# A change to a kernel

A Trainium2 kernel in raw Bass for eight cores. Each change is traced through the code before it is run; then its result is given, and at the end why.

## The inputs

The reference program's inputs, by name, type and shape, before any split over the cores:

~~~text
x: float32 [4, 512, 512]
ctx_1024: float32 [4, 512, 256]
fside_BxSx2_0: float32 [4, 512, 2]
L0_xattn_Wq: float32 [512, 512]
L0_xattn_Wkv: float32 [256, 1024]
L0_xattn_Wout: float32 [512, 512]
L0_xattn_bout: float32 [512]
L0_ffn_w1: float32 [2048, 512]
L0_ffn_w2: float32 [512, 2048]
L0_ffn_gamma: float32 [512]
~~~

## The kernel

This version passes the check below. Parts that the changes do not touch are left out, as marked.

~~~python
from contextlib import ExitStack
import math
import numpy as np
import concourse.bass as bass
from concourse import mybir
F32 = mybir.dt.float32
BF16 = mybir.dt.bfloat16
ALU = mybir.AluOpType
ACT = mybir.ActivationFunctionType
AX = mybir.AxisListType
CORES = 8
P = 128
B, N, DIM = 4, 512, 512
CTX = 256
HEADS, HD = 32, 16
HIDDEN = 2048
SHARES = CORES // B
KEYS = N
QUERIES = N // SHARES
SPAN = KEYS + QUERIES
KT, QT = KEYS // P, QUERIES // P
TILES = KT + QT
CH, CCH, HCH = DIM // P, CTX // P, HIDDEN // P
HPC = P // HD
GH = 4
GROUPS = HEADS // GH
SLOTS = GROUPS
PARTS, TERMS = 3, 6
Q_PART, K_PART = (0, 0, 0, 1, 1, 2), (0, 1, 2, 0, 1, 0)
ROWS = TERMS * HD
MROWS = 2 * GH
TWO_ONES = float(np.array([0x3F803F80], np.uint32).view(np.float32)[0])
A_TILES = GH * QT
PAIRED = 2
OCH = (GROUPS - PAIRED) // 2
COMPACT = 2
COMPACT_COLS = 2 * GH * QUERIES // P
W_LOADS = tuple(range(0, 8193, 1024)), (0, 2048, 5120, 8192)
SUM_PIECE = 1024
SUM_PIECES = CH * HIDDEN // SUM_PIECE
SUM1_SLOTS = {2: 3, 4: 4, 7: 5, 9: 6, 11: 7}
SUM2_SLOTS = {14: 0, 18: 1, 22: 5, 25: 6}
VECTOR_SUMS = (2, 3, 4, 7)
TOTAL_GROUP = 3
POOL_SECOND = 2
SIGNED = SUM_PIECES - POOL_SECOND
START_FILLERS = 11
QUARTERS = 4
QUARTER = HIDDEN // QUARTERS
QUANTIZED = ({"vector": (0,), "gpsimd": (1, 2, 3)}, {"vector": (0, 1), "gpsimd": (2, 3)})
SCALE = 1.0 / math.sqrt(HD)
FREQS = [float(np.float32(10000.0) ** np.float32(-i / 4)) for i in range(4)]
ROUND = 12582912.0
TWO_PI_HI = 6.28125
TWO_PI_LO = 2 * math.pi - TWO_PI_HI
PI_F32 = 3.1415925
LN_EPS = 1e-5
RMS_EPS = 1e-6
class Room:
    def __init__(self, free):
        self.free, self.at = free, 0
    def take(self, *shape):
        size = math.prod(shape)
        piece = self.free[:, self.at:self.at + size]
        self.at += size
        if len(shape) == 1:
            return piece
        names = "abcd"[:len(shape)]
        return piece.rearrange(f"p ({' '.join(names)}) -> p {' '.join(names)}", **dict(zip(names, shape)))
def build(nc, A):
    out_dram = nc.dram_tensor("out_dram", (OCH, 2 * GH, 2, HD, QUERIES), F32, kind="Internal").ap()
    inverse_dram = nc.dram_tensor("inverse_dram", (COMPACT, 2 * GH, QUERIES), F32, kind="Internal").ap()
    with ExitStack() as ctx:
        sb = lambda name, shape, dt=F32: ctx.enter_context(nc.sbuf_tensor(name, shape, dt))
        ps = lambda name, banks=1: ctx.enter_context(nc.psum_tensor(name, [P, banks * 512], F32))
        sem = nc.alloc_semaphore
        ident = sb("ident", [P, P])
        ident_bf = sb("ident_bf", [P, P], BF16)
        ones = sb("ones", [P, P])
        minus_half = sb("minus_half", [P, 1])
        minus_round = sb("minus_round", [P, 1])
        x_in = sb("x_in", [P, QT, DIM])
        w_raw = sb("w_raw", [P, 2, CH * HIDDEN])
        tern = sb("tern", [P, 2, CH * HIDDEN], BF16)
        shift = sb("shift", [P, PAIRED, P])
        row_picks = sb("row_picks", [P, GH, PAIRED])
        own_rows = sb("own_rows", [P, PAIRED])
        table_warmer = sb("table_warmer", [P, 2])
        wout = sb("wout", [P, OCH, DIM])
        wout_last = sb("wout_last", [P, DIM])
        o_last = sb("o_last", [P, QUERIES])
        inv_last = sb("inv_last", [P, QUERIES])
        q_t = sb("q_t", [P, SLOTS, GH, QUERIES], BF16)
        k_t = sb("k_t", [P, SLOTS, GH, KEYS], BF16)
        v = sb("v", [P, KT, HEADS, 2 * HD])
        weights = sb("weights", [P, KT, GH * QUERIES])
        selector = sb("selector", [P, GH])
        neg_max = sb("neg_max", [P, GROUPS, A_TILES, 2])
        neg_rest = sb("neg_rest", [P, A_TILES])
        neg_parts = sb("neg_parts", [P, GROUPS, QT, GH, 2], BF16)
        o_sb = sb("o_sb", [P, 3, QUERIES])
        filler = o_sb[:, 2, :].bitcast(BF16)
        o_t = sb("o_t", [P, OCH, QUERIES])
        sums_t = sb("sums_t", [P, OCH, QUERIES])
        compact = sb("compact", [P, COMPACT, COMPACT_COLS])
        stats = sb("stats", [P, QT, 6])
        mean_var = sb("mean_var", [P, QT, 2])
        var_eps = sb("var_eps", [P, QT])
        rstd = sb("rstd", [P, QT])
        bias = sb("bias", [P, DIM])
        gamma = sb("gamma", [P, DIM])
        h_largest = sb("h_largest", [P, QT, QUARTERS])
        w_sums1 = sb("w_sums1", [P, SUM_PIECES])
# ... lines 114 to 133 left out
        trig_t = table_room.take(2, SPAN)
        roped = Room(w_raw[:, 1, W_LOADS[1][1]:])
        parts = roped.take(2 * PARTS * SPAN // 2).bitcast(BF16).rearrange("p (u r t) -> p u r t", u=2, r=PARTS)
        rot = roped.take(3, SPAN)
        rot_b = roped.take(2, SPAN)
        rot_of = [rot[:, (0, 1, 0, 2)[c], :] for c in range(CH)]
        late = Room(w_raw[:, :, :].rearrange("p m c -> p (m c)"))
        stats3 = late.take(QT, 6)
        mean_var3 = late.take(QT, 2)
        power_in = late.take(QT)
        norm = late.take(QT)
        biggest = late.take(QT)
        limit = late.take(QT)
        floor = late.take(QT)
        to_int = late.take(QT)
        from_int = late.take(QT)
        h_biggest = late.take(QT)
        h_limit = late.take(QT)
        h_inv = late.take(QT)
        h_from_int = late.take(QT)
        x1 = late.take(QT, DIM)
        centered = late.take(QT, DIM)
        hidden = late.take(QT, HIDDEN)
        q_int = late.take(QT * DIM // 2).bitcast(BF16).rearrange("p (n c) -> p n c", n=QT)
        q_int_t = late.take(QT * DIM // 2).bitcast(BF16).rearrange("p (n c t) -> p n c t", n=QT, c=CH)
        h_int = late.take(QT * HIDDEN // 2).bitcast(BF16).rearrange("p (n c) -> p n c", n=QT)
        h_int_t = late.take(QT * HIDDEN // 2).bitcast(BF16).rearrange("p (n c t) -> p n c t", n=QT, c=HCH)
        y = late.take(QT, DIM)
        ps_a = [ps("ps_a0"), ps("ps_a1")]
        ps_b = [ps("ps_b0", 2), ps("ps_b1", 2)]
        ps_t = ps("ps_t")
        ps_o = ps("ps_o")
        pos_landed, ctx_landed, x_landed = sem("pos_landed"), sem("ctx_landed"), sem("x_landed")
        wk_landed, wq_landed = [[sem(f"{name}_landed{c}") for c in range(CH - 1)] for name in ("wk", "wq")]
        wv_landed, wout_landed, const_landed, gamma_landed = sem("wv_landed"), sem("wout_landed"), sem("const_landed"), sem("gamma_landed")
        w_landed = [[sem(f"w_landed{m}_{c}") for c in range(len(W_LOADS[m]) - 1)] for m in range(2)]
        pool_step, consts_made, chain = sem("pool_step"), sem("consts_made"), sem("chain")
        angles_done, sines, trig_spread, trig_turned, tables = sem("angles_done"), sem("sines"), sem("trig_spread"), sem("trig_turned"), sem("tables")
        var_done, rstd_done, xn_done, xn_turned, xt_done = sem("var_done"), sem("rstd_done"), sem("xn_done"), sem("xn_turned"), sem("xt_done")
        k_done, q_done, v_done, v_copied = sem("k_done"), sem("q_done"), sem("v_done"), sem("v_copied")
        k_roped, q_roped, added = sem("k_roped"), sem("q_roped"), sem("added")
        first_added, first_high, first_rest, first_mid, first_low = [[sem(f"{name}_{of}") for of in ("keys", "queries")]
                                                                     for name in ("first_added", "first_high", "first_rest", "first_mid", "first_low")]
# ... lines 177 to 187 left out
        b_done, exp_done, pv_done, o_copied = sem("b_done"), sem("exp_done"), sem("pv_done"), sem("o_copied")
        o_stored = [sem(f"o_stored{g}") for g in range(GROUPS)]
        o_landed = [sem(f"o_landed{c}") for c in range(OCH)]
        sums_landed, inverse_stored = [[sem(f"{name}{c}") for c in range(COMPACT)] for name in ("sums_landed", "inverse_stored")]
        compact_inverted = sem("compact_inverted")
        inverted, scaled, shift_made, sums_moved = sem("inverted"), sem("scaled"), sem("shift_made"), sem("sums_moved")
        inverted_last, scaled_last = sem("inverted_last"), sem("scaled_last")
        paired_masked, outputs_joined = sem("paired_masked"), sem("outputs_joined")
        rows_picked, rows_known = sem("rows_picked"), sem("rows_known")
        bias_added, wo_done, x1_copied, power_ready, powered = sem("bias_added"), sem("wo_done"), sem("x1_copied"), sem("power_ready"), sem("powered")
        centered_done, q_rounded, q_made, q_turned, q_copied = sem("centered_done"), sem("q_rounded"), sem("q_made"), sem("q_turned"), sem("q_copied")
        q_scaled, from_int_made, least_set = sem("q_scaled"), sem("from_int_made"), sem("least_set")
        h_done, gelu_done, h_scaled = sem("h_done"), sem("gelu_done"), sem("h_scaled")
        h_rounded = {engine: sem(f"h_rounded_{engine}") for engine in ("vector", "gpsimd")}
        h_made = [[sem(f"h_made{n}_{part}") for part in range(QUARTERS)] for n in range(QT)]
        h_turned, h_copied = sem("h_turned"), sem("h_copied")
        y_summed, y_done, y_stored = sem("y_summed"), sem("y_done"), sem("y_stored")
        term_rows = lambda term: slice(term, ROWS, TERMS)
        CHUNK_MOVED = 16 * 2 * TERMS
        v_bank = lambda kt: ps_t if kt == 0 else ps_o
        h_bank = lambda n, part: (ps_o, ps_t)[part % 2][:, 0:QUARTER // 2] if n == 0 else ps_b[part // 2][:, part % 2 * QUARTER:part % 2 * QUARTER + QUARTER // 2]
        quarters_by = lambda engine, n, part: sum(len(QUANTIZED[m][engine]) for m in range(n)) + QUANTIZED[n][engine].index(part) + 1
        xt_bank = lambda n: (ps_t[:, :], ps_b[1][:, KEYS:KEYS + DIM])[n]
        with nc.Block() as block:
            @block.sync
            def _(sp):
                def move_keys(c, part):
                    for term in range(TERMS):
                        if K_PART[term] == part:
                            sp.dma_start(k_t[term_rows(term), 2 * c:2 * c + 2, :, :].rearrange("d g h t -> d (g h) t"),
                                         parts[:, c % 2, part, 0:KEYS]).then_inc(qk_landed[c], 16)
                def move_queries(c, part):
                    for term in range(TERMS):
                        if Q_PART[term] == part:
                            sp.dma_start(q_t[term_rows(term), 2 * c:2 * c + 2, :, :].rearrange("d g h t -> d (g h) t"),
                                         parts[:, c % 2, part, KEYS:SPAN]).then_inc(qk_landed[c], 16)
                def load_projections(first, end):
                    for to, name, landed in ((wk, "wk", wk_landed), (wq, "wq", wq_landed)):
                        sp.dma_start(to[:, first:end, :, :], A[name][first:end].rearrange("c p i m -> p c i m")).then_inc(landed[first], 16)
                def copy_selectors(half):
                    first, end = ((1, GROUPS // 2), (GROUPS // 2, GROUPS))[half]
                    sp.wait_ge(first_selector, 1)
                    sp.dma_start(k_t[ROWS:ROWS + MROWS, first:end, :, :].rearrange("p s h k -> p s (h k)"),
                                 k_t[ROWS:ROWS + MROWS, 0, :, :].rearrange("p h k -> p (h k)").unsqueeze(1).broadcast_to([MROWS, end - first, GH * KEYS])
                                 ).then_inc(selectors[half], 16)
                def move_first(k, part):
                    sp.wait_ge((first_high, first_mid, first_low)[part][k], 1)
                    (move_keys, move_queries)[k](0, part)
                def move_part(c, part):
                    if part == 0:
                        sp.wait_ge(high_done, c)
                    elif part == 1:
                        sp.wait_ge(mid_done, c)
                    else:
                        sp.wait_ge(low_done[c], 1)
                    move_keys(c, part)
                    move_queries(c, part)
                def load_w(m, c):
                    first, end = W_LOADS[m][c], W_LOADS[m][c + 1]
                    at = P * (m * CH * HIDDEN + first)
                    sp.dma_start(w_raw[:, m, first:end], A["w"][at:at + P * (end - first)].rearrange("(p k) -> p k", p=P)).then_inc(w_landed[m][c], 16)
                def store_out(g):
                    sp.wait_ge(o_copied, g + 1)
                    sp.dma_start(out_dram[g // 2, GH * (g % 2):GH * (g % 2) + GH].rearrange("h e d t -> (h e d) t"), o_sb[:, g % 3, :]).then_inc(o_stored[g], 16)
                def load_sums(c):
                    for g in (2 * c, 2 * c + 1):
                        sp.wait_ge(o_stored[g], 16)
                    sp.dma_start(compact[:, c, :], out_dram[c, :, 1, 0, :].rearrange("h (a b) -> h a b", b=COMPACT_COLS)).then_inc(sums_landed[c], 16)
                    sp.dma_start(o_t[:, c, :], out_dram[c, :, 0, :, :]).then_inc(o_landed[c], 16)
                def store_inverse(c):
                    sp.wait_ge(compact_inverted, c + 1)
                    sp.dma_start(inverse_dram[c].rearrange("h (a b) -> (h a) b", b=COMPACT_COLS), compact[:, c, :]).then_inc(inverse_stored[c], 16)
                def spread_inverse(c):
                    sp.wait_ge(inverse_stored[c], 16)
                    sp.dma_start(sums_t[:, c, :], inverse_dram[c].unsqueeze(1).broadcast_to([2 * GH, HD, QUERIES])).then_inc(o_landed[c], 16)
                def load_out(c):
                    for g in (2 * c, 2 * c + 1):
                        sp.wait_ge(o_stored[g], 16)
                    for e, to in ((0, o_t), (1, sums_t)):
                        sp.dma_start(to[:, c, :], out_dram[c, :, e, :, :]).then_inc(o_landed[c], 16)
# ... lines 268 to 300 left out
                store_out(1)
                sp.dma_start(gamma[:, :], A["gamma"].partition_broadcast(P)).then_inc(gamma_landed, 16)
                store_out(2)
                load_sums(0)
# ... lines 305 to 320 left out
            def _(pe):
                def fill(bank):
                    pe.matmul(bank, filler[:, 0:P], filler[:, :], start=True, stop=True)
                def project_k(c):
                    if c == 0:
                        pe.wait_ge(ctx_landed, 16)
                    if c < CH - 1:
                        pe.wait_ge(wk_landed[c], 16)
                    if c >= 2:
                        pe.wait_ge(k_roped, c - 1)
                    for cc in range(CCH):
                        mm = pe.matmul(ps_b[c % 2][:, 0:KEYS], wk[:, c, cc, :], ctx_t[:, cc, :], start=(cc == 0), stop=(cc == CCH - 1))
                    mm.then_inc(k_done, 1)
                def project_q(c, rows=range(CH)):
                    if c == 0:
                        pe.wait_ge(xt_done, QT)
                    if c < CH - 1:
                        pe.wait_ge(wq_landed[c], 16)
                    if c >= 2:
                        pe.wait_ge(q_roped, c - 1)
                    for cc in rows:
                        mm = pe.matmul(ps_b[c % 2][:, KEYS:SPAN], wq[:, c, cc, :], x_t[:, cc, :], start=(cc == 0), stop=(cc == CH - 1))
                    if cc == CH - 1:
                        mm.then_inc(q_done, 1)
# ... lines 345 to 356 left out
                def turn_tables():
                    pe.wait_ge(consts_made, 1)
                    pe.wait_ge(trig_spread, 4)
                    for k in range(2):
                        for t in range(TILES):
                            to = ps_a[k][:, bass.ts(t, P)] if t < KT else ps_o[:, bass.ts(QT * k + t - KT, P)]
                            tr = pe.transpose(to, spread_trig[:, k, t, :], ident[:, :])
                    tr.then_inc(trig_turned, 1)
                def turn_x(n):
                    pe.wait_ge(xn_done, n + 1)
                    for c in range(CH):
                        tr = pe.transpose(xt_bank(n)[:, bass.ts(c, P)], xn[:, n, bass.ts(c, P)], ident[:, :])
                    tr.then_inc(xn_turned, 1)
                def logits_a(g, n):
                    if n == 0:
                        pe.wait_ge(qk_landed[g // 2], CHUNK_MOVED)
                    k = A_TILES * g + n
                    if k == 0:
                        pe.wait_ge(tables, 2)
                    if k >= 2:
                        pe.wait_ge(a_taken, k - 1)
                    h, t = n // QT, n % QT
                    pe.matmul(ps_a[k % 2][:, :], q_t[0:ROWS, g % SLOTS, h, bass.ts(t, P)], k_t[0:ROWS, g % SLOTS, h, :],
                              start=True, stop=True).then_inc(a_done, 1)
# ... lines 381 to 412 left out
                def values(g, kt):
                    if g == 0 and kt == 0:
                        pe.wait_ge(v_ones, 1)
                        pe.wait_ge(v_copied, KT)
                    if kt == 0 and g > 0:
                        pe.wait_ge(o_copied, g)
                    pe.wait_ge(exp_done, KT * g + kt + 1)
                    columns = v[:, kt, :, :].rearrange("p h d -> p (h d)")
                    for h in range(GH):
                        at = 2 * HD * (GH * g + h) - (HD if g == GROUPS - 1 else 0)
                        mm = pe.matmul(ps_o[bass.ts(h, 32), 0:QUERIES], columns[:, at:at + 2 * HD], weights[:, kt, bass.ts(h, QUERIES)],
                                       start=(kt == 0), stop=(kt == KT - 1), skip_group_check=True)
                    mm.then_inc(pv_done, 1)
                def move_sums(g):
                    which = g - (GROUPS - PAIRED)
                    if which == 0:
                        pe.wait_ge(shift_made, 1 + PAIRED)
                        pe.wait_ge(w_scaled, 2)
                    pe.wait_ge(o_copied, g + 1)
                    pe.matmul(ps_t[:, 0:QUERIES], shift[:, which, :], o_sb[:, g % 3, :], start=(which == 0), stop=(which == PAIRED - 1)).then_inc(sums_moved, 1)
                def sum_weights(m):
                    pe.wait_ge(w_total_in, m + 1)
                    pe.wait_ge(neg_copied, (TOTAL_GROUP + 1, GROUPS)[m])
                    pe.matmul(ps_t[:, 256 + m:257 + m], ones[:, :], w_sum[:, m:m + 1], start=True, stop=True, skip_group_check=True).then_inc(w_total, 1)
                def add_residual(n):
                    if n == 0:
                        pe.wait_ge(a_taken, A_TILES * GROUPS)
                    pe.wait_ge(bias_added, n + 1)
                    pe.matmul(ps_a[n][:, :], ident[:, :], x_in[:, n, :], start=True, stop=False)
                def project_out(n, c):
                    if n == 0 and c == 0:
                        pe.wait_ge(wout_landed, 32)
                    pe.wait_ge(scaled, c + 1)
                    pe.matmul(ps_a[n][:, :], o_t[:, c, bass.ts(n, P)], wout[:, c, :], start=False, stop=False)
                def project_last(n):
                    pe.wait_ge(scaled_last, n + 1)
                    pe.matmul(ps_a[n][:, :], o_last[:, bass.ts(n, P)], wout_last[:, :], start=False, stop=True).then_inc(wo_done, 1)
                def turn_q(n):
                    pe.wait_ge(q_made, n + 1)
                    rows = (ps_t, ps_o)[n][:, 0:DIM // 2].bitcast(BF16)
                    if n == 0:
                        pe.wait_ge(scaled_last, QT)
                    for c in range(CH):
                        tr = pe.transpose(rows[:, bass.ts(c, P)], q_int[:, n, bass.ts(c, P)], ident_bf[:, :])
                    tr.then_inc(q_turned, 1)
                def first_layer(n, part):
                    if n == 0 and part == 0:
                        pe.wait_ge(cut_made, SUM_PIECES)
                        pe.wait_ge(exp_done, KT * GROUPS)
                    pe.wait_ge(q_copied, n + 1)
                    if n > 0:
                        pe.wait_ge(gelu_done, QUARTERS * (n - 1) + part + 1)
# ... lines 465 to 469 left out
                def turn_h(n, part):
# ... lines 471 to 473 left out
                    elif part < 2:
                        pe.wait_ge(q_copied, QT)
                    else:
                        pe.wait_ge(h_copied, part - 1)
# ... lines 478 to 542 left out
                for g in range(1, GROUPS):
                    for kt in range(KT):
                        ahead, quarter = divmod(KT * g + 6 + kt, KT)
                        if ahead < GROUPS:
                            logits_a(ahead, 2 * quarter)
                        if (g, kt) != (1, 0):
                            logits_b(g, kt)
                        if ahead < GROUPS:
                            logits_a(ahead, 2 * quarter + 1)
                        if kt == 2 and g + 1 < GROUPS:
                            turn_max(g + 1)
                        if kt == 1 and g == TOTAL_GROUP:
                            sum_weights(0)
                        if kt == 1 and g == GROUPS - 1:
                            sum_weights(1)
                        if kt < 2 and g > 1:
                            values(g - 1, kt + 2)
                        if kt >= 2:
                            values(g, kt - 2)
                        if g == GROUPS - 2 and kt == 2:
                            add_residual(0)
                values(GROUPS - 1, KT - 2)
                move_sums(GROUPS - 2)
                values(GROUPS - 1, KT - 1)
                move_sums(GROUPS - 1)
                project_out(0, 0)
                project_out(0, 1)
                project_out(0, 2)
                project_last(0)
                add_residual(1)
                for c in range(OCH):
                    project_out(1, c)
                project_last(1)
                turn_q(0)
                for part in range(QUARTERS):
                    if part == QUARTERS - 1:
                        turn_q(1)
                    first_layer(0, part)
                for part in range(QUARTERS):
                    if part == QUARTERS - 1:
                        turn_h(0, 0)
                    first_layer(1, part)
                turn_h(0, 1)
                parts_of = [(n, part) for n in range(QT) for part in range(QUARTERS)]
                for at, (n, part) in enumerate(parts_of):
                    second_layer(n, part, range(1))
                    if 1 < at + 1 < len(parts_of):
# ... lines 590 to 592 left out
            def _(act):
                def sum_piece(c):
                    if c * SUM_PIECE in W_LOADS[0]:
                        act.wait_ge(w_landed[0][W_LOADS[0].index(c * SUM_PIECE)], 16)
                    if c > 0:
                        act.wait_ge(w_summed1, c)
                    act.activation(junk[:, 0:SUM_PIECE], w_raw[:, 0, bass.ts(c, SUM_PIECE)], ACT.Abs, accum_out=w_sums1[:, c:c + 1]).then_inc(w_summed1, 1)
                def sum_second(c):
                    act.wait_ge(w_landed[1][sum(c * SUM_PIECE >= end for end in W_LOADS[1][1:])], 16)
                    at = list(SUM2_SLOTS.values()).index(c)
                    if at == 0:
                        act.wait_ge(w_summed1, SUM_PIECES)
                    else:
                        act.wait_ge(w_summed2, at)
                    act.activation(junk[:, 0:SUM_PIECE], w_raw[:, 1, bass.ts(c, SUM_PIECE)], ACT.Abs, accum_out=w_sums2[:, c:c + 1]).then_inc(w_summed2, 1)
                def sign_piece(c):
                    act.wait_ge(w_rounded, SUM_PIECES + c - POOL_SECOND + 1)
                    cols = bass.ts(c, SUM_PIECE)
                    act.activation(tern[:, 1, cols], w_raw[:, 1, cols], ACT.Sign, bias=minus_round[:, 0:1]).then_inc(signs_made, 1)
                def copy_xt(n):
                    act.wait_ge(xn_turned, n + 1)
                    act.activation(x_t[:, :, bass.ts(n, P)], xt_bank(n).rearrange("p (c t) -> p c t", t=P), ACT.Copy).then_inc(xt_done, 1)
                def copy_v(kt):
                    act.wait_ge(v_done, kt + 1)
                    act.activation(v[:, kt, :, 0:HD], v_bank(kt)[:, :].rearrange("p (h d) -> p h d", d=HD), ACT.Copy).then_inc(v_copied, 1)
                def first_parts(k, cols, part):
                    act.wait_ge((first_added, first_rest)[part][k], 1)
                    act.activation(parts[:, 0, part, cols], rot[:, 0, cols], ACT.Copy).then_inc((first_high, first_mid)[part][k], 1)
                def high_second():
                    act.wait_ge(added, 1)
                    act.activation(parts[:, 1, 0, :], rot_of[1], ACT.Copy).then_inc(high_done, 1)
                def middle_second():
                    act.wait_ge(rest_done[1], 1)
                    act.activation(parts[:, 1, 1, :], rot_of[1], ACT.Copy).then_inc(mid_done, 1)
                def copy_max(g):
                    act.wait_ge(neg_turned, g + 1)
                    rows = ps_t[ROWS:ROWS + MROWS, 0:QUERIES // 2].bitcast(BF16)
                    act.activation(q_t[ROWS:ROWS + MROWS, g, :, :], rows.unsqueeze(1).broadcast_to([MROWS, GH, QUERIES]), ACT.Copy).then_inc(neg_copied, 1)
                def copy_out(g):
                    act.wait_ge(pv_done, KT * (g + 1))
                    if g >= 3:
                        act.wait_ge(o_stored[g - 3], 16)
                    act.activation(o_sb[:, g % 3, :], ps_o[:, 0:QUERIES], ACT.Copy).then_inc(o_copied, 1)
                def exponent(g, kt):
                    act.wait_ge(b_done, KT * g + kt + 1)
                    if g == 0 and kt == 2:
                        act.wait_ge(q_roped, CH)
                    if g > 0:
                        act.wait_ge(pv_done, KT * (g - 1) + kt + 1)
                    act.activation(weights[:, kt, :], ps_b[kt % 2][:, :], ACT.Exp, scale=SCALE).then_inc(exp_done, 1)
                def copy_q(n):
                    act.wait_ge(q_turned, n + 1)
                    act.activation(q_int_t[:, n, :, :].rearrange("p c t -> p (c t)"), (ps_t, ps_o)[n][:, 0:DIM // 2].bitcast(BF16), ACT.Copy).then_inc(q_copied, 1)
                def gelu(n, part):
                    act.wait_ge(h_done, QUARTERS * n + part + 1)
                    act.wait_ge(from_int_made, n + 1)
                    act.activation(hidden[:, n, bass.ts(part, QUARTER)], ps_b[part // 2][:, bass.ts(part % 2, QUARTER)], ACT.Gelu, scale=from_int[:, n:n + 1]).then_inc(gelu_done, 1)
                def copy_x1(n):
                    act.wait_ge(centered_done, n + 1)
                    act.activation(x1[:, n, :], ps_a[n][:, :], ACT.Copy).then_inc(x1_copied, 1)
                def copy_h(n, part):
                    act.wait_ge(h_turned, QUARTERS * n + part + 1)
                    act.activation(h_int_t[:, n, bass.ts(part, QUARTER // P), :].rearrange("p c t -> p (c t)"), h_bank(n, part).bitcast(BF16), ACT.Copy).then_inc(h_copied, 1)
# ... lines 656 to 662 left out
                for k in range(2):
                    act.activation(trig_t[:, k, 0:KEYS], ps_a[k][:, :], ACT.Copy).then_inc(tables, 1)
                act.activation(trig_t[:, :, KEYS:SPAN], ps_o[:, :].rearrange("p (k t) -> p k t", k=2), ACT.Copy).then_inc(tables, 1)
                for n in range(QT):
                    copy_xt(n)
# ... lines 668 to 718 left out
            def _(dve):
                count = [0]
                def chained(ins):
                    count[0] += 1
                    ins.then_inc(chain, 1)
                    dve.wait_ge(chain, count[0])
                flat = lambda t: t.rearrange("p a t f -> p (a t f)")
                def angles():
# ... lines 727 to 737 left out
                    chained(dve.scalar_tensor_tensor(flat(angle), flat(turns), -TWO_PI_LO, flat(angle), ALU.mult, ALU.add))
                    dve.tensor_scalar(flat(angle), flat(angle), PI_F32, -PI_F32, ALU.min, ALU.max).then_inc(angles_done, 1)
                def spread_tables():
                    dve.wait_ge(sines, 1)
                    rows = spread_trig.rearrange("p k t (e f h) -> p k t e f h", e=2, h=HPC)
                    for k in range(2):
                        for e in range(2):
                            dve.tensor_scalar(rows[:, k, :, e, :, :], trig[:, k, :, :].unsqueeze(3).broadcast_to([P, TILES, 8, HPC]),
                                              -1.0 if (k, e) == (0, 0) else 1.0, None, ALU.mult).then_inc(trig_spread, 1)
                def layernorm_stats(n):
                    dve.wait_ge(x_landed, 16)
                    chained(dve.bn_stats(stats[:, n, :], x_in[:, n, :]))
                    chained(dve.bn_aggr(mean_var[:, n, :], stats[:, n, :]))
                    dve.tensor_scalar(var_eps[:, n:n + 1], mean_var[:, n, 1:2], LN_EPS, None, ALU.add).then_inc(var_done, 1)
                def layernorm(n):
                    dve.wait_ge(rstd_done, n + 1)
                    dve.tensor_scalar(xn[:, n, :], x_in[:, n, :], mean_var[:, n, 0:1], rstd[:, n:n + 1], ALU.subtract, ALU.mult).then_inc(xn_done, 1)
                def rotate(c, at, width, source_done, done):
                    u, cols = c % 2, slice(at, at + width)
                    dve.wait_ge(source_done, c + 1)
                    dve.tensor_tensor(rot_of[c][:, cols], ps_b[u][:, cols], trig_t[:, 1, cols], ALU.mult)
                    for e in range(2):
                        to, other = slice(64 * e, 64 * e + 64), slice(64 - 64 * e, 128 - 64 * e)
                        ins = dve.tensor_tensor(rot_b[to, u, cols], ps_b[u][other, cols], trig_t[to, 0, cols], ALU.mult)
                    ins.then_inc(done, 1)
                def rotate_k(c):
                    if c == 2:
                        for of in range(2):
                            dve.wait_ge(first_low[of], 1)
                    if c == 3:
                        dve.wait_ge(added, 1)
                    rotate(c, 0, KEYS, k_done, k_roped)
                def rotate_q(c):
                    rotate(c, KEYS, QUERIES, q_done, q_roped)
                def first_sum(k, cols):
                    dve.wait_ge((k_roped, q_roped)[k], 1)
                    dve.tensor_tensor(rot[:, 0, cols], rot[:, 0, cols], rot_b[:, 0, cols], ALU.add).then_inc(first_added[k], 1)
                def first_remainder():
                    dve.wait_ge(first_high[0], 1)
                    dve.tensor_tensor(rot[:, 0, 0:KEYS], rot[:, 0, 0:KEYS], parts[:, 0, 0, 0:KEYS], ALU.subtract).then_inc(first_rest[0], 1)
                def first_lowest():
                    dve.wait_ge(first_mid[0], 1)
                    dve.tensor_tensor(parts[:, 0, 2, 0:KEYS], rot[:, 0, 0:KEYS], parts[:, 0, 1, 0:KEYS], ALU.subtract).then_inc(first_low[0], 1)
                def take_max(g, n):
                    k = A_TILES * g + n
                    dve.wait_ge(a_done, k + 1)
                    dve.tensor_reduce(neg_max[:, g, n, 0:1], ps_a[k % 2][:, :], AX.X, ALU.max, negate=True).then_inc(a_taken, 1)
                def maxima(g, e):
                    return neg_max[:, g, :, e].rearrange("p (h t) -> p h t", h=GH)
                def max_part(g, e):
                    return neg_parts[:, g, :, :, e].rearrange("p t h -> p h t")
                def split_high(g):
                    dve.wait_ge(a_taken, A_TILES * (g + 1))
                    dve.tensor_reduce(max_part(g, 0), maxima(g, 0).unsqueeze(3), AX.X, ALU.max).then_inc(neg_high, 1)
                def split_low(g):
                    dve.wait_ge(neg_high, 3 * g + 1)
                    dve.tensor_reduce(maxima(g, 1), max_part(g, 0).unsqueeze(3), AX.X, ALU.max, negate=True).then_inc(neg_high, 1)
                    dve.wait_ge(neg_high, 3 * g + 2)
                    dve.tensor_reduce(neg_rest[:, :], neg_max[:, g, :, :], AX.X, ALU.add).then_inc(neg_high, 1)
                    dve.wait_ge(neg_high, 3 * g + 3)
                    dve.tensor_reduce(max_part(g, 1), neg_rest.rearrange("p (h t e) -> p h t e", h=GH, e=1), AX.X, ALU.max).then_inc(neg_ready, 1)
                def sum_second(c):
                    dve.wait_ge(w_landed[1][sum(c * SUM_PIECE >= end for end in W_LOADS[1][1:])], 16)
                    dve.tensor_reduce(w_sums2[:, c:c + 1], w_raw[:, 1, bass.ts(c, SUM_PIECE)], AX.X, ALU.add, apply_absolute_value=True).then_inc(vector_summed, 1)
                def add_sums(m):
                    if m == 0:
                        dve.wait_ge(w_summed1, SUM_PIECES)
                    else:
                        dve.wait_ge(w_summed2, len(SUM2_SLOTS))
                        dve.wait_ge(vector_summed, len(VECTOR_SUMS))
                    dve.tensor_reduce(w_sum[:, m:m + 1], (w_sums1, w_sums2)[m][:, :], AX.X, ALU.add).then_inc(w_total_in, 1)
                def scale_weights(m):
                    dve.wait_ge(w_total, m + 1)
                    chained(dve.tensor_scalar(w_mean[:, m:m + 1], ps_t[:, 256 + m:257 + m], 1.0 / (DIM * HIDDEN), 1e-5, ALU.mult, ALU.max))
                    dve.reciprocal(w_scale[:, m:m + 1], w_mean[:, m:m + 1]).then_inc(w_scaled, 1)
                def invert(c, t):
                    dve.wait_ge(o_landed[c], 32)
                    dve.reciprocal(sums_t[:, c, bass.ts(t, P)], sums_t[:, c, bass.ts(t, P)]).then_inc(inverted, 1)
                def invert_compact(c):
                    dve.wait_ge(sums_landed[c], 16)
                    dve.reciprocal(compact[:, c, :], compact[:, c, :]).then_inc(compact_inverted, 1)
                def scale(c):
                    if c < COMPACT:
                        dve.wait_ge(o_landed[c], 32)
                    else:
                        dve.wait_ge(inverted, QT)
                    dve.tensor_tensor(o_t[:, c, :], o_t[:, c, :], sums_t[:, c, :], ALU.mult).then_inc(scaled, 1)
                def pick_rows():
                    dve.wait_ge(rows_picked, 3)
                    dve.tensor_reduce(own_rows[:, :], row_picks.rearrange("p h e -> p e h"), AX.X, ALU.max).then_inc(rows_known, 1)
                def mask_paired():
                    dve.wait_ge(o_copied, GROUPS - 1)
                    dve.wait_ge(rows_known, 1)
                    dve.tensor_scalar(o_last[:, :], o_sb[:, (GROUPS - 2) % 3, :], own_rows[:, 0:1], None, ALU.mult).then_inc(paired_masked, 1)
                def join_outputs(n):
                    tokens = bass.ts(n, P)
                    if n == 0:
                        dve.wait_ge(o_copied, GROUPS)
                        dve.wait_ge(paired_masked, 1)
                    dve.scalar_tensor_tensor(o_last[:, tokens], o_sb[:, (GROUPS - 1) % 3, tokens], own_rows[:, 1:2], o_last[:, tokens], ALU.mult, ALU.add).then_inc(outputs_joined, 1)
                def invert_last(n):
                    tokens = bass.ts(n, P)
                    dve.wait_ge(sums_moved, PAIRED)
                    dve.reciprocal(inv_last[:, tokens], ps_t[:, tokens]).then_inc(inverted_last, 1)
                def scale_last(n):
                    tokens = bass.ts(n, P)
                    dve.wait_ge(inverted_last, n + 1)
                    dve.wait_ge(outputs_joined, n + 1)
                    dve.tensor_tensor(o_last[:, tokens], o_last[:, tokens], inv_last[:, tokens], ALU.mult).then_inc(scaled_last, 1)
                def normalize(n):
                    dve.wait_ge(wo_done, n + 1)
                    chained(dve.bn_stats(stats3[:, n, :], ps_a[n][:, :]))
                    dve.bn_aggr(mean_var3[:, n, :], stats3[:, n, :]).then_inc(power_ready, 1)
                    dve.wait_ge(power_ready, n + 1)
                    dve.wait_ge(gamma_landed, 16)
                    dve.scalar_tensor_tensor(centered[:, n, :], ps_a[n][:, :], mean_var3[:, n, 0:1], gamma[:, :], ALU.subtract, ALU.mult).then_inc(centered_done, 1)
                    dve.wait_ge(centered_done, n + 1)
                    chained(dve.tensor_reduce(biggest[:, n:n + 1], centered[:, n, :], AX.X, ALU.max, apply_absolute_value=True))
                    dve.wait_ge(powered, 3 * n + 3)
                    chained(dve.tensor_scalar(limit[:, n:n + 1], biggest[:, n:n + 1], floor[:, n:n + 1], 1 / 127.0, ALU.max, ALU.mult))
                    dve.reciprocal(to_int[:, n:n + 1], limit[:, n:n + 1]).then_inc(q_scaled, 1)
                    dve.wait_ge(q_scaled, n + 1)
                    dve.tensor_scalar(centered[:, n, :], centered[:, n, :], to_int[:, n:n + 1], ROUND, ALU.mult, ALU.add).then_inc(q_rounded, 1)
                    dve.wait_ge(q_rounded, n + 1)
                    dve.tensor_scalar(q_int[:, n, :], centered[:, n, :], ROUND, None, ALU.subtract).then_inc(q_made, 1)
                    dve.tensor_scalar(from_int[:, n:n + 1], limit[:, n:n + 1], norm[:, n:n + 1], w_mean[:, 0:1], ALU.mult, ALU.mult).then_inc(from_int_made, 1)
                def quantize_h(n):
                    for part in range(QUARTERS - 1):
                        dve.wait_ge(gelu_done, QUARTERS * n + part + 1)
                        largest = dve.tensor_reduce(h_largest[:, n, part:part + 1], hidden[:, n, bass.ts(part, QUARTER)], AX.X, ALU.max, apply_absolute_value=True)
                    chained(largest)
                    dve.wait_ge(least_set, 1)
                    dve.tensor_reduce(h_biggest[:, n:n + 1], h_largest[:, n, :], AX.X, ALU.max)
                    dve.wait_ge(gelu_done, QUARTERS * (n + 1))
                    chained(dve.tensor_reduce(h_limit[:, n:n + 1], hidden[:, n, bass.ts(QUARTERS - 1, QUARTER)], AX.X, ALU.max, apply_absolute_value=True))
                    chained(dve.tensor_scalar(h_limit[:, n:n + 1], h_limit[:, n:n + 1], h_biggest[:, n:n + 1], 1 / 127.0, ALU.max, ALU.mult))
                    dve.reciprocal(h_inv[:, n:n + 1], h_limit[:, n:n + 1]).then_inc(h_scaled, 1)
                    dve.wait_ge(h_scaled, n + 1)
                    for part in QUANTIZED[n]["vector"]:
                        piece = hidden[:, n, bass.ts(part, QUARTER)]
                        dve.tensor_scalar(piece, piece, h_inv[:, n:n + 1], ROUND, ALU.mult, ALU.add).then_inc(h_rounded["vector"], 1)
                        dve.wait_ge(h_rounded["vector"], quarters_by("vector", n, part))
                        dve.tensor_scalar(h_int[:, n, bass.ts(part, QUARTER)], piece, ROUND, None, ALU.subtract).then_inc(h_made[n][part], 1)
                    chained(dve.tensor_scalar(h_from_int[:, n:n + 1], h_limit[:, n:n + 1], w_mean[:, 1:2], None, ALU.mult))
                def finish(n):
                    dve.wait_ge(y_summed, n + 1)
                    dve.wait_ge(x1_copied, n + 1)
                    dve.scalar_tensor_tensor(y[:, n, :], ps_a[n][:, :], h_from_int[:, n:n + 1], x1[:, n, :], ALU.mult, ALU.add).then_inc(y_done, 1)
                dve.memset(o_sb[:, 2, :], 0.0).then_inc(filler_made, 1)
                dve.memset(h_largest[:, :, QUARTERS - 1:QUARTERS], 1e-5).then_inc(least_set, 1)
                angles()
# ... lines 889 to 922 left out
                            scale_weights(0)
                        if g == 5 and n == 3:
                            invert_compact(1)
                    if g + 2 < GROUPS:
                        split_high(g + 2)
                        split_low(g + 2)
                    if g == 1:
                        pick_rows()
                    if g == 3:
                        invert_compact(0)
                scale(0)
                for c in VECTOR_SUMS:
                    sum_second(c)
                add_sums(1)
                scale(1)
                scale_weights(1)
                for t in range(QT):
                    invert(OCH - 1, t)
                scale(OCH - 1)
                mask_paired()
                for n in range(QT):
                    if n == 0:
                        join_outputs(n)
                    invert_last(n)
                    if n > 0:
                        join_outputs(n)
                    scale_last(n)
                dve.wait_ge(cut_made, SUM_PIECES)
                for n in range(QT):
                    normalize(n)
                dve.wait_ge(cut_made, SUM_PIECES + POOL_SECOND)
                for n in range(QT):
                    quantize_h(n)
                for n in range(QT):
                    finish(n)
            @block.gpsimd
            def _(pool):
                def inverse_root(n):
                    pool.wait_ge(var_done, n + 1)
                    pool.tensor_tensor(rstd[:, n:n + 1], var_eps[:, n:n + 1], minus_half[:, :], ALU.pow).then_inc(rstd_done, 1)
                def add(c):
                    pool.wait_ge(k_roped, c + 1)
                    pool.wait_ge(q_roped, c + 1)
                    pool.tensor_tensor(rot_of[c], rot_of[c], rot_b[:, c % 2, :], ALU.add).then_inc(added, 1)
                def first_queries():
                    cols = slice(KEYS, SPAN)
                    pool.wait_ge(first_high[1], 1)
                    pool.tensor_tensor(rot[:, 0, cols], rot[:, 0, cols], parts[:, 0, 0, cols], ALU.subtract).then_inc(first_rest[1], 1)
                    pool.wait_ge(first_mid[1], 1)
                    pool.tensor_tensor(parts[:, 0, 2, cols], rot[:, 0, cols], parts[:, 0, 1, cols], ALU.subtract).then_inc(first_low[1], 1)
                def rest(c):
                    pool.wait_ge(high_done, c)
                    pool.tensor_tensor(rot_of[c], rot_of[c], parts[:, c % 2, 0, :], ALU.subtract).then_inc(rest_done[c], 1)
                def high(c):
                    pool.wait_ge(added, c)
                    pool.wait_ge(qk_landed[c - 2], CHUNK_MOVED)
                    pool.tensor_scalar(parts[:, c % 2, 0, :], rot_of[c], 1.0, 1.0, ALU.mult, ALU.mult).then_inc(high_done, 1)
                def middle(c):
                    pool.wait_ge(rest_done[c], 1)
                    pool.tensor_scalar(parts[:, c % 2, 1, :], rot_of[c], 1.0, 1.0, ALU.mult, ALU.mult).then_inc(mid_done, 1)
                def low(c):
                    pool.wait_ge(mid_done, c)
                    pool.tensor_tensor(parts[:, c % 2, 2, :], rot_of[c], parts[:, c % 2, 1, :], ALU.subtract).then_inc(low_done[c], 1)
                def round_piece(m, c):
                    if (m, c) == (0, 0):
                        pool.wait_ge(w_scaled, 1)
                    piece = w_raw[:, m, bass.ts(c, SUM_PIECE)]
                    pool.tensor_scalar(piece, piece, w_scale[:, m:m + 1], ROUND, ALU.mult, ALU.add).then_inc(w_rounded, 1)
                def whole_piece(m, c):
                    if (m, c) == (0, 0):
                        pool.wait_ge(q_done, CH)
                        pool.wait_ge(v_done, KT)
                    if (m, c) == (1, 0):
                        pool.wait_ge(w_summed2, len(SUM2_SLOTS))
                    pool.wait_ge(w_rounded, c + 1 if m == 0 else SUM_PIECES + SIGNED + c + 1)
                    pool.tensor_scalar(tern[:, m, bass.ts(c, SUM_PIECE)], w_raw[:, m, bass.ts(c, SUM_PIECE)], -ROUND, 1.0, ALU.add, ALU.mult).then_inc(pieces_whole, 1)
                def cut_piece(m, c):
                    pool.wait_ge(pieces_whole, SUM_PIECES * m + c + 1)
                    piece = tern[:, m, bass.ts(c, SUM_PIECE)]
                    pool.tensor_scalar(piece, piece, 1.0, -1.0, ALU.min, ALU.max).then_inc(cut_made, 1)
                def add_bias(n):
                    pool.wait_ge(const_landed, 16)
                    pool.tensor_tensor(x_in[:, n, :], x_in[:, n, :], bias[:, :], ALU.add).then_inc(bias_added, 1)
                def power(n):
                    pool.wait_ge(power_ready, n + 1)
                    pool.tensor_scalar(power_in[:, n:n + 1], mean_var3[:, n, 1:2], 1.0 + RMS_EPS, RMS_EPS * LN_EPS, ALU.mult, ALU.add).then_inc(powered, 1)
                    pool.wait_ge(powered, 3 * n + 1)
                    pool.tensor_tensor(norm[:, n:n + 1], power_in[:, n:n + 1], minus_half[:, :], ALU.pow).then_inc(powered, 1)
                    pool.wait_ge(powered, 3 * n + 2)
                    pool.tensor_scalar(floor[:, n:n + 1], power_in[:, n:n + 1], norm[:, n:n + 1], 1e-5, ALU.mult, ALU.mult).then_inc(powered, 1)
                def make_h(n, part):
                    pool.wait_ge(h_scaled, n + 1)
                    piece = hidden[:, n, bass.ts(part, QUARTER)]
                    pool.tensor_scalar(piece, piece, h_inv[:, n:n + 1], ROUND, ALU.mult, ALU.add).then_inc(h_rounded["gpsimd"], 1)
                    pool.wait_ge(h_rounded["gpsimd"], quarters_by("gpsimd", n, part))
                    pool.tensor_scalar(h_int[:, n, bass.ts(part, QUARTER)], piece, -ROUND, 1.0, ALU.add, ALU.mult).then_inc(h_made[n][part], 1)
                pool.memset(minus_half[:, :], -0.5).then_inc(pool_step, 1)
                pool.memset(ident[:, :], 0.0).then_inc(pool_step, 1)
                pool.memset(minus_round[:, :], -ROUND).then_inc(pool_step, 1)
                pool.wait_ge(pool_step, 2)
                pool.affine_select(out=ident[:, :], in_=ident[:, :], compare_op=ALU.not_equal, fill=1.0, base=0,
                                   pattern=[[-1, P]], channel_multiplier=1).then_inc(consts_made, 1)
                pool.wait_ge(consts_made, 1)
                pool.tensor_scalar(ident_bf[:, :], ident[:, :], 1.0, None, ALU.mult).then_inc(consts_made, 1)
                own = selector[:, :]
                pool.memset(own, 1.0).then_inc(selector_made, 1)
# ... lines 1029 to 1078 left out
INPUTS = ("x", "ctx_t", "pos", "wq", "wk", "wv", "wout", "wout_last", "bout", "w", "gamma")
def kernel(x, ctx_1024, fside_BxSx2_0, L0_xattn_Wq, L0_xattn_Wkv, L0_xattn_Wout, L0_xattn_bout,
# ... lines 1081 to 1090 left out
    both = [rows(np.asarray(L0_ffn_w1).T, CH).reshape(P, -1), rows(np.asarray(L0_ffn_w2).T, HCH).reshape(P, -1)]
# ... lines 1092 to 1103 left out
    for core in range(CORES):
# ... lines 1105 to 1112 left out
    A = {name: nc.dram_tensor("in_" + name, in_maps[0]["in_" + name].shape, F32, kind="ExternalInput").ap() for name in INPUTS}
    A["out"] = nc.dram_tensor("out", (QT, P, DIM), F32, kind="ExternalOutput").ap()
# ... lines 1115 to 1118 left out
~~~

## The check

Each version is built for the chip and then run in the instruction-level simulator with its race detector on. The run must end, and the outputs must be finite and agree with the reference within bounds. A version can fail by a data race, a semaphore race, a deadlock, NaN or inf, wrong values, a read of memory that it has not written, or a refusal by the build. The simulator fills memory that was never written with NaN and refuses most reads of bytes that still belong to an earlier tile.

## Change 1, to the kernel above

~~~diff
--- before.py
+++ after.py
@@ -89,7 +89,6 @@
         wout = sb("wout", [P, OCH, DIM])
         wout_last = sb("wout_last", [P, DIM])
         o_last = sb("o_last", [P, QUERIES])
-        inv_last = sb("inv_last", [P, QUERIES])
         q_t = sb("q_t", [P, SLOTS, GH, QUERIES], BF16)
         k_t = sb("k_t", [P, SLOTS, GH, KEYS], BF16)
         v = sb("v", [P, KT, HEADS, 2 * HD])
@@ -152,7 +151,6 @@
         h_inv = late.take(QT)
         h_from_int = late.take(QT)
         x1 = late.take(QT, DIM)
-        centered = late.take(QT, DIM)
         hidden = late.take(QT, HIDDEN)
         q_int = late.take(QT * DIM // 2).bitcast(BF16).rearrange("p (n c) -> p n c", n=QT)
         q_int_t = late.take(QT * DIM // 2).bitcast(BF16).rearrange("p (n c t) -> p n c t", n=QT, c=CH)
@@ -207,6 +205,7 @@
         v_bank = lambda kt: ps_t if kt == 0 else ps_o
         h_bank = lambda n, part: (ps_o, ps_t)[part % 2][:, 0:QUARTER // 2] if n == 0 else ps_b[part // 2][:, part % 2 * QUARTER:part % 2 * QUARTER + QUARTER // 2]
         quarters_by = lambda engine, n, part: sum(len(QUANTIZED[m][engine]) for m in range(n)) + QUANTIZED[n][engine].index(part) + 1
+        centered = (ps_o[:, :], ps_t[:, :])
         xt_bank = lambda n: (ps_t[:, :], ps_b[1][:, KEYS:KEYS + DIM])[n]
         with nc.Block() as block:
             @block.sync
@@ -561,11 +560,12 @@
                             values(g, kt - 2)
                         if g == GROUPS - 2 and kt == 2:
                             add_residual(0)
+                        if g == GROUPS - 2 and kt == 3:
+                            project_out(0, 0)
                 values(GROUPS - 1, KT - 2)
                 move_sums(GROUPS - 2)
                 values(GROUPS - 1, KT - 1)
                 move_sums(GROUPS - 1)
-                project_out(0, 0)
                 project_out(0, 1)
                 project_out(0, 2)
                 project_last(0)
@@ -832,34 +832,36 @@
                 def join_outputs(n):
                     tokens = bass.ts(n, P)
                     if n == 0:
-                        dve.wait_ge(o_copied, GROUPS)
+                        dve.wait_ge(pv_done, KT * GROUPS)
                         dve.wait_ge(paired_masked, 1)
-                    dve.scalar_tensor_tensor(o_last[:, tokens], o_sb[:, (GROUPS - 1) % 3, tokens], own_rows[:, 1:2], o_last[:, tokens], ALU.mult, ALU.add).then_inc(outputs_joined, 1)
+                    dve.scalar_tensor_tensor(o_last[:, tokens], ps_o[:, tokens], own_rows[:, 1:2], o_last[:, tokens], ALU.mult, ALU.add).then_inc(outputs_joined, 1)
                 def invert_last(n):
                     tokens = bass.ts(n, P)
                     dve.wait_ge(sums_moved, PAIRED)
-                    dve.reciprocal(inv_last[:, tokens], ps_t[:, tokens]).then_inc(inverted_last, 1)
+                    dve.reciprocal(ps_t[:, tokens], ps_t[:, tokens]).then_inc(inverted_last, 1)
                 def scale_last(n):
                     tokens = bass.ts(n, P)
                     dve.wait_ge(inverted_last, n + 1)
                     dve.wait_ge(outputs_joined, n + 1)
-                    dve.tensor_tensor(o_last[:, tokens], o_last[:, tokens], inv_last[:, tokens], ALU.mult).then_inc(scaled_last, 1)
+                    dve.tensor_tensor(o_last[:, tokens], ps_t[:, tokens], o_last[:, tokens], ALU.mult).then_inc(scaled_last, 1)
                 def normalize(n):
                     dve.wait_ge(wo_done, n + 1)
                     chained(dve.bn_stats(stats3[:, n, :], ps_a[n][:, :]))
                     dve.bn_aggr(mean_var3[:, n, :], stats3[:, n, :]).then_inc(power_ready, 1)
                     dve.wait_ge(power_ready, n + 1)
                     dve.wait_ge(gamma_landed, 16)
-                    dve.scalar_tensor_tensor(centered[:, n, :], ps_a[n][:, :], mean_var3[:, n, 0:1], gamma[:, :], ALU.subtract, ALU.mult).then_inc(centered_done, 1)
+                    if n > 0:
+                        dve.wait_ge(q_copied, n)
+                    dve.scalar_tensor_tensor(centered[n], ps_a[n][:, :], mean_var3[:, n, 0:1], gamma[:, :], ALU.subtract, ALU.mult).then_inc(centered_done, 1)
                     dve.wait_ge(centered_done, n + 1)
-                    chained(dve.tensor_reduce(biggest[:, n:n + 1], centered[:, n, :], AX.X, ALU.max, apply_absolute_value=True))
+                    chained(dve.tensor_reduce(biggest[:, n:n + 1], centered[n], AX.X, ALU.max, apply_absolute_value=True))
                     dve.wait_ge(powered, 3 * n + 3)
                     chained(dve.tensor_scalar(limit[:, n:n + 1], biggest[:, n:n + 1], floor[:, n:n + 1], 1 / 127.0, ALU.max, ALU.mult))
                     dve.reciprocal(to_int[:, n:n + 1], limit[:, n:n + 1]).then_inc(q_scaled, 1)
                     dve.wait_ge(q_scaled, n + 1)
-                    dve.tensor_scalar(centered[:, n, :], centered[:, n, :], to_int[:, n:n + 1], ROUND, ALU.mult, ALU.add).then_inc(q_rounded, 1)
+                    dve.tensor_scalar(centered[n], centered[n], to_int[:, n:n + 1], ROUND, ALU.mult, ALU.add).then_inc(q_rounded, 1)
                     dve.wait_ge(q_rounded, n + 1)
-                    dve.tensor_scalar(q_int[:, n, :], centered[:, n, :], ROUND, None, ALU.subtract).then_inc(q_made, 1)
+                    dve.tensor_scalar(q_int[:, n, :], centered[n], ROUND, None, ALU.subtract).then_inc(q_made, 1)
                     dve.tensor_scalar(from_int[:, n:n + 1], limit[:, n:n + 1], norm[:, n:n + 1], w_mean[:, 0:1], ALU.mult, ALU.mult).then_inc(from_int_made, 1)
                 def quantize_h(n):
                     for part in range(QUARTERS - 1):
@@ -941,11 +943,9 @@
                 scale(OCH - 1)
                 mask_paired()
                 for n in range(QT):
-                    if n == 0:
-                        join_outputs(n)
+                    join_outputs(n)
+                for n in range(QT):
                     invert_last(n)
-                    if n > 0:
-                        join_outputs(n)
                     scale_last(n)
                 dve.wait_ge(cut_made, SUM_PIECES)
                 for n in range(QT):
~~~

### Trace

1. The diff, hunk by hunk.
 - `inv_last` (SBUF, 256 fp32 per partition) is removed.
 - `centered` leaves the `late` room, so `hidden`, `q_int`, `q_int_t`, `h_int`, `h_int_t` and `y` move down by 1024 words in `w_raw`.
 - `centered = (ps_o[:, :], ps_t[:, :])`: two PSUM banks, 512 fp32 each.
 - PE: `project_out(0, 0)` moves to g = 6, kt = 3; bank `ps_a[0]`, semaphores `wout_landed` and `scaled`.
 - `join_outputs` reads `ps_o` under `pv_done` instead of `o_sb[:, 1]` under `o_copied`.
 - `invert_last` works in place in `ps_t`, and `scale_last` takes `ps_t` as its first input.
 - `normalize` uses `centered[n]`, with a new wait `q_copied >= n` for n = 1.
 - DVE order becomes join 0, join 1, invert 0, scale 0, invert 1, scale 1.

2. The late room. `stats3` takes 12 words, `mean_var3` 4 and eleven two-word items 22, so `x1` is 38..1062. After the change `hidden` is 1062..5158, `q_int` ..5670, `q_int_t` ..6182, `h_int` ..8230, `h_int_t` ..10278 and `y` ..11302. The plane m = 1 starts at 8192.
 Does any write now precede a last read of the raw weights? In plane 0, `normalize` starts after `dve.wait_ge(cut_made, SUM_PIECES)`, and `first_layer(0, 0)` waits for the same 8 before `gelu` can write `hidden`. That covers every word below 8192.
 In plane 1, words 8192..11302 are pieces 0 to 3, which ACT signs. The last 38 words of `h_int` (n = 1, part 3) are written by Pool after `h_scaled` = 2, which follows all eight `gelu` calls on ACT. `h_int_t` is written by ACT itself, and each row of `y` is written after the same row of both. The old layout also put `h_int`, `h_int_t` and `y` into these signed pieces, further up. The place of `sign_piece` in ACT's program is left out, so this closes only if the signs precede the second-row gelus there.

3. The moved `project_out(0, 0)`. `ahead` at g = 6, kt = 1 is divmod(31, 4) = (7, 3), the last logits tile; at kt = 2 it is 8. `add_residual(0)` then waits `a_taken >= 64` and starts the group in `ps_a[0]`. One trip later `project_out(0, 0)` adds with `start=False`, so bank and order are sound.
 Can `scaled >= 1` wait on PE work behind it? `scale(0)` follows the DVE group loop, whose last `take_max` needs only the 64 logits tiles already issued. It also waits `o_landed[0] >= 32`: `load_sums(0)` plus `spread_inverse(0)`. The SP order in lines 305 to 320 is left out. Stores needed by the three chunks go up to g = 5, and `store_out(5)` waits `o_copied >= 6`, meaning `values(5, 3)`, issued at g = 6, kt = 1. That is ahead of the new wait, so no printed line closes a cycle.

4. In-place inversion. `invert_last(0)` waits `sums_moved >= 2`, so both `move_sums` matmuls have completed. It reads and writes `ps_t[:, 0:128]` in fp32, legal for VectorE. `scale_last` has one PSUM tensor input and one SBUF tensor input, within the limit of one PSUM tensor input per VectorE instruction that the Trainium skill (PSUM page) gives. `dve.wait_ge(inverted_last, n + 1)` orders the read after the write. The next PE write of `ps_t` is `turn_q(0)`, which waits `scaled_last >= 2`. Closed.

5. The joins. `join_outputs(0)` now waits `pv_done >= 32` and `paired_masked >= 1`, then reads `ps_o[:, 0:128]`; `join_outputs(1)` reads `ps_o[:, 128:256]` without a further wait. The values match what `copy_out(7)` copies, since that is a plain Copy of `ps_o[:, 0:QUERIES]`. `o_last` was written by `mask_paired`, and `paired_masked` covers it.
 Who else uses `ps_o` at that time? PE's `values(7, 3)` has completed. ACT's `copy_out(7)` still exists, because `move_sums(7)` waits `o_copied >= 8`. Its waits are `pv_done >= KT * 8 = 32` and `o_stored[4]`, and then it reads all 256 columns over all 128 partitions.

6. Is there any order between `copy_out(7)` on ACT and the two joins on DVE? From ACT to DVE, the removed line `dve.wait_ge(o_copied, GROUPS)` was the link. The remaining link is `sums_moved >= 2` in `invert_last`, which follows both joins in the new order. `mask_paired` waits only `o_copied >= 7`, one copy too early. From DVE to ACT, `copy_out` waits for neither `outputs_joined` nor `scaled_last`. The pair is therefore unordered.
 Where the earlier DVE work has finished, both engines are released by the same increment of `pv_done` to 32 and read the same bank in all four quadrants.

7. Do two reads count? The PSUM page of the Trainium skill says that two engines on one bank and quadrant at once give `PSUM_COLLISION`, reads against reads included, with wrong data for the readers. Disjoint columns do not help.
 The kernel's own code keeps such pairs apart elsewhere: `copy_x1(n)` reads `ps_a[n]` only after `centered_done`, so after DVE's reads of that bank, and `move_sums` waits `w_scaled >= 2` before PE writes other columns of `ps_t`. The new pair has no such wait. This is a bank conflict, and the removed `o_copied` wait was what ordered these two engines there.

8. `centered[0]` in `ps_o`. Its write follows `wo_done >= 1`, hence `scaled_last`, `sums_moved` and `copy_out(7)`; it is ordered. Meanwhile `turn_q(0)` waits `q_made >= 1` and writes `ps_t`. `turn_q(1)` writes `ps_o` after `q_made` = 2, long after the last read of `centered[0]`. Closed.

9. `centered[1]` in `ps_t`. `turn_q(0)` writes there and `copy_q(0)` reads there; the new `dve.wait_ge(q_copied, 1)` orders both before DVE writes. `q_copied` = 1 needs `q_made` = 1, which comes from `normalize(0)`. ACT's order of `copy_q(0)` against `copy_x1(1)` is left out. If `copy_x1(1)` came first there would be a cycle through `centered_done` = 2, but the printed lines do not show it. First-row `turn_h` uses `ps_o` and `ps_t` only after hidden values are quantized, which follows both normalizations.

10. Weighing. The in-place PSUM arithmetic closes on the printed waits, and the relocated buffers close but for the left-out place of `sign_piece`. The ACT order for `copy_q(0)` stays unseen. The fault shown by printed lines is the unordered pair `copy_out(7)` and `join_outputs` on bank `ps_o`, met before `normalize`. The forecast is a race report for that PSUM bank; the remaining doubt is whether the detector counts a read against a read.

Verdict before the run: it fails with a data race (chance of passing: 27 in 100).

### Result

The version failed with a data race.

~~~text
PsumBankConflict: PSUM bank conflict (core 0): DVE READ(ps_o) and the earlier Activation READ(ps_o) both use PSUM bank 7, partitions 0-31, and nothing orders them: the earlier instruction is Activation instruction #78 and engine DVE is only synchronized with Activation instructions through #77.
Prior Instruction I-1181 : ACT Activation wait:S[o_stored4]>=16 out=[dt.float32@o_sb_set+256:[[768, 128], [1, 256]]] in=[dt.float32@ps_o_set:[[512, 128], [1, 256]], 0, 1, 0] func=ActivationFunctionType.Copy  update:S[o_copied]++1
Current Instruction I-1567 : DVE TensorScalarPtr wait:S[paired_masked]>=1 out=[dt.float32@o_last_set:[[256, 128], [1, 128]]] in=[dt.float32@ps_o_set:[[512, 128], [1, 128]], dt.float32@own_rows_set+1:[[2, 128], [1, 1]], dt.float32@o_last_set:[[256, 128], [1, 128]]] op0=AluOpType.mult reverse0=False op1=AluOpType.add reverse1=False apply_transpose=False is_tensor_scalar_addr=False is_scalar_tensor_tensor=True is_tensor_tensor_scan=False negate_second_output=False  update:S[outputs_joined]++1
~~~

## Trying a fix

Step 6 found it: DVE I-1567 is `join_outputs(0)`, ACT I-1181 (#78) is `copy_out(7)`, both reading bank 7. Replacing `o_copied` by `pv_done` set it off. Restoring `o_copied >= 8` orders both joins after the copy and covers `pv_done` through `copy_out`.

~~~diff
--- before.py
+++ after.py
@@ -833,5 +833,5 @@
                     tokens = bass.ts(n, P)
                     if n == 0:
-                        dve.wait_ge(pv_done, KT * GROUPS)
+                        dve.wait_ge(o_copied, GROUPS)
                         dve.wait_ge(paired_masked, 1)
                     dve.scalar_tensor_tensor(o_last[:, tokens], ps_o[:, tokens], own_rows[:, 1:2], o_last[:, tokens], ALU.mult, ALU.add).then_inc(outputs_joined, 1)
~~~

`copy_out(7)` itself waits `pv_done >= 32` and never waits for a join, so the restored wait orders values, copy and joins without a cycle. The joins still read `ps_o`. The run had already passed `paired_masked` and the moved `project_out(0, 0)`. The remaining risk is later: if ACT's left-out order puts `copy_x1(1)` before `copy_q(0)`, the new `q_copied` wait deadlocks, and the shifted late room rests on left-out sign placement. Chance of passing: 80 in 100.

The patched version passed the check.

The pass confirms that the restored wait cures the conflict with no cycle; the patched version was not run on a chip. It gives up the joins starting on `pv_done` beside `copy_out(7)`, an overlap that the bank does not allow; they still read `ps_o`. Making `copy_out(7)` wait for `outputs_joined` 2 would be another place. The forecast's two remaining risks, ACT's order and the sign placement, rested on left-out lines.

## Why change 1 failed

The deciding rule is on the PSUM page of the Trainium skill: two engines on one bank and quadrant at once conflict, reads against reads included. Before the change, the wait for `o_copied` protected these lines, and DVE read SBUF there, so the copy was the only read of the bank at that point.

On a chip, overlapping reads would raise `PSUM_COLLISION` and mostly return wrong data; how often they overlap was not run.

The trace in hindsight. The forecast was right. Steps 5 to 7 decided it and hold. The result settles step 10's doubt: the detector counts a read against a read.

Step 9's conditional is true: with `copy_x1(1)` ahead of `copy_q(0)` on ACT there would be a cycle through `centered_done` = 2. The patched version keeps the wait `q_copied` 1 and its run ended, so ACT does not use that order. The first stop does not settle the open points of steps 2 and 9, which rested on left-out lines: the place of `sign_piece` and ACT's order of `copy_q(0)`. The patched version keeps those edits and met no failure in the simulator.

Step 2 is false in "pieces 0 to 3, which ACT signs" and in calling all of them signed pieces. With `POOL_SECOND` = 2, Pool rounds and cuts pieces 0 and 1 of plane 1 itself (`whole_piece` and `cut_piece`), and ACT signs from piece 2. Words 8192 to 10239 are therefore covered by the printed `dve.wait_ge(cut_made, SUM_PIECES + POOL_SECOND)` before `quantize_h`, and only the words from 10240 on depend on the signs.

To carry over. When a reader on one engine is redirected from an SBUF copy to the PSUM bank itself, check that a wait still orders it against the other engine's copy out of that bank wherever the two share a quadrant, even though both only read.
